# A change to a kernel

A Trainium2 kernel in raw Bass. Each change is traced through the code before it is run; then its result is given, and at the end why.

## The inputs

From the reference program:

~~~python
kernel_name = 'mk_prb_d1_jaxref_r8_18aa20'
~~~

The reference program's inputs, by name, type and shape:

~~~text
L0_attn_x: float32 [2, 1024, 256]
L0_attn_wq_down: float32 [256, 192]
L0_attn_wq_nope: float32 [192, 2048]
L0_attn_wq_rope: float32 [192, 1024]
L0_attn_wkv_down: float32 [256, 64]
L0_attn_wv_up: float32 [64, 3072]
L0_attn_wk_nope: float32 [64, 2048]
L0_attn_wk_rope: float32 [64, 1024]
L0_attn_wo: float32 [3072, 256]
L0_ffn_gate_w: float32 [32, 256]
L0_ffn_w_gate_proj: float32 [32, 96, 256]
L0_ffn_w_up_proj: float32 [32, 96, 256]
L0_ffn_w_down_proj: float32 [32, 256, 96]
~~~

## The kernel

This version passes the check below. Parts that the changes do not touch are left out, as marked.

~~~python
import numpy as np
import concourse.bass as bass
import concourse.mybir as mybir
from contextlib import ExitStack
F32 = mybir.dt.float32
F32R = mybir.dt.float32r
ALU = mybir.AluOpType
ACT = mybir.ActivationFunctionType
AXX, AXXY = mybir.AxisListType.X, mybir.AxisListType.XY
B, T, C = 2, 1024, 256
N = B * T
H, DN, DR = 16, 128, 64
D = DN + DR
QR, KVR = 192, 64
E, I, TOPK = 32, 96, 8
P = 128
NT = N // P
CH = 512
NCH = N // CH
TPC = CH // P
# ... lines 21 to 26 left out
def ge(engine, semaphore, value):
    if not isinstance(value, int) or value > 0:
        engine.wait_ge(semaphore, value)
def tensors(nc, ctx, specs):
    return [ctx.enter_context(nc.sbuf_tensor(name, shape, dt)) for name, shape, dt in specs]
def fold_nope(nc, raw_a, out):
    qn = raw_a[:, 0:512].rearrange("p (e n) -> p e n", e=2)
    kn = raw_a[:, 512:640].rearrange("p (e n) -> p e n", e=2)
    for part in range(2):
        for at, e in ((0, 1), (64, 0)):
            mm = nc.tensor.matmul(out[:, part * P + at:part * P + at + 64], qn[:, e, part * P:(part + 1) * P],
                                  kn[:, e, :], start=True, stop=True)
    return mm
def prepare(nc, d, keep):
    ctx = ExitStack()
    with ctx:
        ident = keep["ident"]
        x, xn, wl, wkg, stats, mv, var, std, rinv, tmp = tensors(nc, ctx, [
            ("x", [P, NT, C], F32), ("xn", [P, NT, C], F32),
            ("wl", [P, 2, 3 * P], F32), ("wkg", [P, 2, KVR + E], F32),
            ("stats", [P, NT, 6], F32), ("mv", [P, NT, 2], F32), ("var", [P, NT], F32), ("std", [P, NT], F32),
            ("rinv", [P, NT], F32), ("rtmp", [P, NT], F32)])
        xT, = tensors(nc, ctx, [("xT", [P, 2, N], F32)])
        ps_t = [[ctx.enter_context(nc.psum_tensor(f"ps_t{h}{k}", [P, CH], F32)) for k in range(2)] for h in range(2)]
        ps_l = [ctx.enter_context(nc.psum_tensor(f"ps_l{k}", [P, CH], F32)) for k in range(3)]
        ps_n = ctx.enter_context(nc.psum_tensor("ps_n", [P, CH], F32))
# ... lines 53 to 59 stand in the diff
        hi_copied, lo_done, ahead_loaded, xT_stored = sem("hi_copied"), sem("lo_done"), sem("ahead_loaded"), sem("xT_stored")
        misc_ready, rope_in, rope_sin, rope_sum, hi_done, latent_lo, rope_lo = (
            keep[n] for n in ("misc_ready", "rope_in", "rope_sin", "rope_sum", "hi_done", "latent_lo", "rope_lo"))
        t1, qhi, qlo, khi = keep["t1"], keep["qhi0"], keep["qlo0"], keep["khi"][0]
        sh = keep["xtf"][:, :, :].rearrange("p k (g c) -> p (k g) c", c=CH)
        first_banks = {"QR0": ps_t[0][1], "KR0": ps_t[1][0], "QL0": ps_t[1][1]}
        block = ctx.enter_context(nc.Block())
        xv = d["x"].rearrange("(n p) c -> p n c", p=P)
        @block.sync
        def _(sp):
            for g in range(NCH):
                sp.dma_start(x[:, g * TPC:(g + 1) * TPC, :], xv[:, g * TPC:(g + 1) * TPC, :]).then_inc(x_loaded[g], 16)
                if g == 0:
                    sp.dma_start(wl[:, :, :], d["wl"]).then_inc(weights_loaded, 16)
                if g == 1:
                    sp.dma_start(wkg[:, :, :], d["wkg"]).then_inc(wkg_loaded, 16)
                if g == 2:
                    sp.dma_start(keep["raw_a"][:, :], d["a"][0]).then_inc(a_first_loaded, 16)
# ... lines 78 to 89 stand in the diff
            def normalise(g):
                tiles = range(g * TPC, (g + 1) * TPC)
                q = slice(g * TPC, (g + 1) * TPC)
                dve.wait_ge(x_loaded[g], 16)
                for t in tiles:
                    nc.vector.bn_stats(stats[:, t, :], x[:, t, :]).then_inc(stats_done, 1)
                dve.wait_ge(stats_done, TPC * (g + 1))
                for t in tiles:
                    nc.vector.bn_aggr(mv[:, t, :], stats[:, t, :]).then_inc(aggregated, 1)
                dve.wait_ge(aggregated, TPC * (g + 1))
                nc.vector.tensor_scalar(var[:, q], mv[:, q, 1], EPS, None, ALU.add).then_inc(norm_step, 1)
# ... lines 101 to 103 left out
                nc.vector.tensor_tensor(tmp[:, q], rinv[:, q], rinv[:, q], ALU.mult).then_inc(norm_step, 1)
                dve.wait_ge(norm_step, 6 * g + 3)
                nc.vector.tensor_tensor(tmp[:, q], tmp[:, q], var[:, q], ALU.mult).then_inc(norm_step, 1)
                dve.wait_ge(norm_step, 6 * g + 4)
                nc.vector.tensor_scalar(tmp[:, q], tmp[:, q], -0.5, 1.5, ALU.mult, ALU.add).then_inc(norm_step, 1)
# ... lines 109 to 129 left out
            def split_first_weights():
                dve.wait_ge(a_first_loaded, 16)
                raw = keep["raw_a"][:, 640:1024]
# ... lines 133 to 138 left out
            def rotate_first():
# ... lines 140 to 144 left out
                for n in range(2):
                    dve.wait_ge(rope_in, 2 * n + 2)
                    nc.vector.tensor_tensor(sh[:, n, :], sh[:, n, :], keep["sinv"][:, 0:CH], ALU.mult).then_inc(rope_sin, 1)
                for n in range(2):
                    dve.wait_ge(rope_sin, n + 1)
                    nc.vector.tensor_tensor(t1[:, n, :], t1[:, n, :], sh[:, n, :], ALU.add).then_inc(rope_sum, 1)
            def first_latent_low():
                ps = first_banks["QL0"]
                dve.wait_ge(hi_done, 2)
                nc.vector.tensor_tensor(qlo[1][0:64, 0:CH], ps[0:64, :], qhi[1][0:64, 0:CH].bitcast(F32), ALU.subtract).then_inc(latent_lo, 1)
                nc.vector.tensor_tensor(qlo[0][64:P, 0:CH], ps[64:P, :], qhi[0][64:P, 0:CH].bitcast(F32), ALU.subtract).then_inc(latent_lo, 1)
# ... lines 156 to 162 left out
            low_parts(2)
            rotate_first()
            first_latent_low()
# ... lines 166 to 173 stand in the diff
                nc.gpsimd.tensor_tensor(qlo[e][rows, 0:CH], t1[rows, 0, :], qhi[e][rows, 0:CH].bitcast(F32), ALU.subtract).then_inc(rope_lo, 1)
            pool.wait_ge(rope_lo, 2)
        @block.scalar
        def _(act):
            act.dma_start(ident[:, :], d["ident"]).then_inc(ident_loaded, 16)
# ... lines 179 to 181 left out
            def take_xT(g):
                act.wait_ge(transposed, 2 * TPC * (g + 1))
                for k in range(2):
                    nc.scalar.activation(xT[:, k, g * CH:(g + 1) * CH], ps_t[g % 2][k][:, :], ACT.Copy).then_inc(xT_ready, 1)
# ... lines 186 to 204 left out
            def first_latent_hi():
                act.wait_ge(misc_ready, 3)
                ps = first_banks["QL0"]
                nc.scalar.activation(qhi[1][0:64, 0:CH], ps[0:64, :], ACT.Copy).then_inc(hi_done, 1)
                nc.scalar.activation(qhi[0][64:P, 0:CH], ps[64:P, :], ACT.Copy).then_inc(hi_done, 1)
            def first_rope_hi(n):
                to = khi if n else qhi
# ... lines 212 to 242 left out
        def _(pe):
# ... lines 244 to 251 left out
            def latents(g):
                s = slice(g * CH, (g + 1) * CH)
                pe.wait_ge(xT_ready, 2 * (g + 1))
                for m, lows in ((2, 3), (0, 4), (1, 5)):
                    ge(pe, lo_done, 5 * (g - 1) + lows if g else 0)
                    ge(pe, hi_copied, 7 * (g - 1) + lows if g else 0)
                    for k in range(2):
                        mm = nc.tensor.matmul(ps_l[m][:, :], wl[:, k, m * P:(m + 1) * P], xT[:, k, s], start=k == 0, stop=k == 1)
                    mm.then_inc(latent_ready, 1)
            def natural(g):
                ge(pe, hi_copied, 7 * g)
                for j in range(TPC):
                    for k in range(2):
                        mm = nc.tensor.matmul(ps_n[:, j * (KVR + E):(j + 1) * (KVR + E)], xT[:, k, (g * TPC + j) * P:(g * TPC + j + 1) * P],
                                              wkg[:, k, :], start=k == 0, stop=k == 1)
                mm.then_inc(natural_ready, 1)
            def project_first():
# ... lines 269 to 273 left out
                for name, passes in (
# ... lines 275 to 277 left out
                    for n, (w, moving) in enumerate(passes):
                        mm = nc.tensor.matmul(first_banks[name][:, :], w, moving, start=n == 0, stop=n == len(passes) - 1)
# ... lines 280 to 291 left out
            fold_nope(nc, keep["raw_a"], ps_t[0][0]).then_inc(folded, 1)
# ... lines 293 to 298 left out
ROUND = 1024
UNITS = ROUND // CH
SLOTS = 3
# ... lines 302 to 307 stand in the diff
        source = d["wT"][bass.ds(turn * TURN_EXPERTS + expert, 1), :].broadcast_to([end - first, ROUND])
        sp.dma_start(to[first:end, :], source).then_inc(loaded, 16)
ROUTED = 16 * 2
TILES = T // P
# ... lines 312 to 315 left out
def misc_order(first=False, last=False):
# ... lines 317 to 365 left out
U = 2 * TILES
# ... lines 367 to 370 left out
def attend(nc, d, keep):
    ctx = ExitStack()
    with ctx:
        khi, klo, kvn = keep["khi"], keep["klo"], keep["kvn"]
        qhi, qlo = ([keep[f"q{w}0"], [ctx.enter_context(nc.sbuf_tensor(f"q{w}1{e}", [P, T], F32R)) for e in range(2)]] for w in ("hi", "lo"))
        cosv, sinv, ident, raw_a, raw_b = (keep[n] for n in ("cosv", "sinv", "ident", "raw_a", "raw_b"))
        causal, rhi, rlo, lhi, llo = (keep[n] for n in ("causal", "rhi", "rlo", "lhi", "llo"))
        rest, shifted, top, total = tensors(nc, ctx, [
            ("rest", [P, NT, E], F32), ("shifted", [P, NT, E], F32), ("top", [P, NT, 8], F32), ("total", [P, NT], F32)])
        logits, w2 = keep["logits"], keep["w2"]
        bhi, blo = tensors(nc, ctx, [("bhi", [P, 256], F32R), ("blo", [P, 256], F32R)])
        sh = keep["xtf"][:, :, :].rearrange("p k (g c) -> p (k g) c", c=CH)
        t1 = keep["t1"]
        rec, on, ohi, olo = tensors(nc, ctx, [
            ("rec", [P, CH], F32), ("on", [P, CH], F32), ("ohi", [P, CH], F32R), ("olo", [P, CH], F32R)])
        wst = t1[0:E, :, :].rearrange("p g c -> p (g c)")
        prob = [[ctx.enter_context(nc.sbuf_tensor(f"prob{par}{e}", [P, (TILES - 1 + par) * P], F32)) for e in range(2)] for par in range(2)]
        pt = [ctx.enter_context(nc.sbuf_tensor(f"pt{par}", [P, 2, TILES - 1 + par, P], F32)) for par in range(2)]
# ... lines 389 to 395 stand in the diff
        def bank_of(b, name):
            if b is None:
                return start_banks[name]
            return ps_s[SPARE[name]][:, 1, :] if name in SPARE else ps_x
        sem = lambda name: ctx.enter_context(nc.semaphore(name))
        a_loaded, b_loaded = sem("a_loaded"), sem("b_loaded")
        route_step, route_exp = sem("route_step"), sem("route_exp")
        scores_ready, max_done, exp_done, pv_done = sem("scores_ready"), sem("max_done"), sem("exp_done"), sem("pv_done")
        turned, copied = [sem(f"turned{x}") for x in range(2)], [sem(f"copied{x}") for x in range(2)]
        misc_ready = keep["misc_ready"]
        a_split, b_split = keep["a_split"], sem("b_split")
        w_rows, w_stored = sem("w_rows"), sem("w_stored")
        rope_in, rope_sin, rope_sum, hi_done, latent_lo, rope_lo = (
            keep[n] for n in ("rope_in", "rope_sin", "rope_sum", "hi_done", "latent_lo", "rope_lo"))
        linv_done, widened, rec_copied, on_done, ohi_done, olo_done, y_added = (sem("linv_done"), sem("widened"), sem("rec_copied"), sem("on_done"),
                                                                       sem("ohi_done"), sem("olo_done"), sem("y_added"))
# ... lines 412 to 462 left out
        def _(pe):
            def side(i, b, name, products):
                held = None if b is None else misc_predecessor(i, b, name)
# ... lines 466 to 471 left out
            def fold_b(i, b):
# ... lines 473 to 475 left out
                def products(out):
                    for e in range(2):
                        for h in range(2):
                            mm = nc.tensor.matmul(out[64 * e:64 * e + 64, 0:C], vt[:, e, h, :], wo[:, e, h, :], start=h == 0, stop=h == 1)
                    return mm
                side(i, b, "B", products)
            def project(i, b, name, p, to_b):
# ... lines 483 to 492 left out
                def products(out):
                    for n, (w, x) in enumerate(passes):
                        mm = nc.tensor.matmul(out[:, :], w, x, start=n == 0, stop=n == len(passes) - 1)
                    return mm
                side(i, b, name, products)
            def scores(i, b, t, e, half):
# ... lines 499 to 508 left out
                if t == TPC and half == 1:
                    held = ("KR1" if e else "QR1") if not is_last(i, b) else "W1" if e else "W3"
# ... lines 511 to 517 left out
                mm = nc.tensor.matmul(out[:, 0:width], qlo[b][e][:, q], khi[b][e][:, kk], start=False, stop=True, skip_group_check=True)
                if diagonal:
                    mm.then_inc(scores_ready, 1)
            def turn(s, t, e, g):
# ... lines 522 to 525 left out
                for at, j in enumerate(groups_of(t)[g]):
                    mm = nc.tensor.transpose(ps_t[x][:, at * P:(at + 1) * P], prob[t % 2][e][:, j * P:(j + 1) * P], ident[:, :])
                mm.then_inc(turned[x], 1)
            def values(s, b, t):
# ... lines 530 to 535 left out
                at = slice(t % TPC * P, (t % TPC + 1) * P)
                for j in range(t + 1):
                    for e in range(2):
                        mm = nc.tensor.matmul(ps_o[64 * e:64 * e + 64, at], kvn[:, b * 8 + j, :], pt[t % 2][:, e, j, :], start=j == 0, stop=j == t)
                        if j == t:
                            mm.then_inc(pv_done, 1)
            def turn_weights(i, b, name):
                g = int(name[1])
                pe.wait_ge(route_step, 2 * NT + 6)
                def products(out):
                    for j in range(TPC):
                        mm = nc.tensor.transpose(out[0:E, j * P:(j + 1) * P], w2[:, g * TPC + j, :], ident[:, :])
                    return mm
                side(i, b, name, products)
            def spread(out):
                for t in range(TPC):
                    mm = nc.tensor.transpose(out[:, t * P:(t + 1) * P], rec[:, t * P:(t + 1) * P], ident[:, :])
                return mm
            def reciprocals(i, b, name, s, c):
# ... lines 555 to 564 stand in the diff
                side(i, b, name, lambda out: out_products(out, m))
            def body(i):
                for b in range(B):
                    s = i * 2 + b
# ... lines 569 to 650 left out
                project(0, None, name, 0, 0)
            pairs_loop(pe, body)
            s, t = 2 * PAIRS - 1, TILES - 1
# ... lines 654 to 665 stand in the diff
        @block.scalar
        def _(act):
            def exponent(s, t, e):
                u = s * U + 2 * t + e
                act.wait_ge(max_done, u + 1)
                before, old = (s, t - 2) if t >= 2 else (s - 1, t + TILES - 2)
                taken = before * TURNS_PER_S + turns_before(old) + 1
                if old >= TPC:
                    ge(act, turned[1], taken + e)
# ... lines 675 to 678 left out
                nc.scalar.activation(prob[t % 2][e][:, 0:len(halves) * width].rearrange("p (h k) -> p h k", k=width),
                                     ps_s[e][:, 0:len(halves), 0:width], ACT.Exp, bias=nm[:, e:e + 1], scale=-1.0,
                                     accum_out=lsum[:, t // TPC, t % TPC, e:e + 1]).then_inc(exp_done, 1)
# ... lines 682 to 697 left out
            def latent_hi(i, b, c, to_b):
                act.wait_ge(misc_ready, misc(i, b, f"QL{c}") + 1)
                ps = bank_of(b, f"QL{c}")
# ... lines 701 to 703 left out
            def rope_hi(s, c, to_b, which=(0, 1)):
                cs = slice(c * CH, (c + 1) * CH)
                for k in which:
                    g, to = 2 * c + k, khi if k else qhi
# ... lines 708 to 710 left out
            def out_hi(s, c, last_y):
# ... lines 712 to 714 left out
                nc.scalar.activation(ohi[:, :], on[:, :], ACT.Copy).then_inc(ohi_done, 1)
            def store_turned(i, b, g):
                act.wait_ge(misc_ready, misc(i, b, f"W{g}") + 1)
                act.wait_ge(rope_lo, 8 * B * PAIRS)
                nc.scalar.activation(wst[:, g * CH:(g + 1) * CH], bank_of(b, f"W{g}")[0:E, :], ACT.Copy).then_inc(w_rows, 1)
            def body(i):
                for b in range(B):
                    s = i * 2 + b
                    earlier = b == 1 or not is_first(i)
                    more = not is_last(i, b)
                    for t in range(TILES):
# ... lines 726 to 729 left out
                        if t == 2 and earlier:
                            last = misc(i, 0, "Y1") if b else misc(i, 0, "QR0") - 1
                            out_hi(s - 1, 1, last)
# ... lines 733 to 738 stand in the diff
                            take_turned(sp, tp, 0, 0)
                        if t == TPC + 1:
                            take_reciprocals(misc(i, b, "L0"), bank_of(b, "L0"))
                        if t == TPC:
                            widen(s, 0)
                        if more and t == TILES - 1:
                            rope_hi(s + 1, 1, 1 - b, (0, 1) if is_last(i) else (0,))
                        if more and t == 2:
# ... lines 747 to 754 left out
                        if more and t in (TPC - 1, TPC):
                            rope_hi(s + 1, 0, 1 - b, (t - TPC + 1,))
                        if earlier and t == 0 and more:
# ... lines 758 to 769 stand in the diff
                            act.wait_ge(route_step, NT + 1)
                            nc.scalar.activation(shifted[:, :, :], shifted[:, :, :], ACT.Exp).then_inc(route_exp, 1)
            latent_hi(0, None, 1, 0)
            pairs_loop(act, body)
            s, t = 2 * PAIRS - 1, TILES - 1
# ... lines 775 to 780 left out
        def _(dve):
            def rope_products(i, b, name, s):
                c = int(name[2])
                g = 2 * c + (name[0] == "K")
                ps = bank_of(b, name)
# ... lines 786 to 789 left out
            def latent_low(i, b, c, s, to_b):
                ps = bank_of(b, f"QL{c}")
# ... lines 792 to 818 left out
            def take_turned(s, t, e, g):
# ... lines 820 to 823 left out
                nc.vector.tensor_copy(pt[t % 2][:, e, blocks[0]:blocks[-1] + 1, :].rearrange("p j q -> p (j q)"),
                                      ps_t[1][:, 0:len(blocks) * P]).then_inc(copied[1], 1)
            def invert(s, c):
                dve.wait_ge(exp_done, s * U + (c + 1) * 2 * TPC)
                ge(dve, rec_copied, s * 2 + c - 1)
                nc.vector.reciprocal(linv[:, c, :, :], lsum[:, c, :, :]).then_inc(linv_done, 1)
            def normalise(s, c):
                dve.wait_ge(rec_copied, s * 2 + c + 1)
                dve.wait_ge(pv_done, 2 * (s * TILES + (c + 1) * TPC))
                ge(dve, olo_done, s * 2 + c)
                nc.vector.tensor_tensor(on[:, :], ps_o[:, :], rec[:, :], ALU.mult).then_inc(on_done, 1)
# ... lines 835 to 842 stand in the diff
                    nc.vector.tensor_tensor(klo[0][e][rows, 0:CH], t1[rows, 1, :], khi[0][e][rows, 0:CH].bitcast(F32),
                                            ALU.subtract).then_inc(rope_lo, 1)
            def body(i):
                for b in range(B):
                    s = i * 2 + b
                    earlier = b == 1 or not is_first(i)
                    more = not is_last(i, b)
                    for t in range(TILES):
# ... lines 851 to 892 left out
                        if t == 1 and earlier:
                            normalise(s - 1, 1)
                        if t == TILES - 1:
# ... lines 896 to 901 stand in the diff
                            route_weights()
            def route_choice(part):
                if part == 0:
                    for t in range(NT):
                        nc.vector.max(top[:, t, :], logits[:, t, :]).then_inc(route_step, 1)
                elif part == 1:
                    dve.wait_ge(route_step, NT)
                    nc.vector.tensor_tensor(shifted[:, :, :], logits[:, :, :], top[:, :, 0:1].broadcast_to([P, NT, E]),
                                            ALU.subtract).then_inc(route_step, 1)
# ... lines 911 to 913 left out
            def route_weights():
                dve.wait_ge(route_step, 2 * NT + 1)
                nc.vector.tensor_tensor(rest[:, :, :], rest[:, :, :], logits[:, :, :], ALU.not_equal).then_inc(route_step, 1)
                dve.wait_ge(route_step, 2 * NT + 2)
                dve.wait_ge(route_exp, 1)
                nc.vector.tensor_tensor(rest[:, :, :], rest[:, :, :], shifted[:, :, :], ALU.mult).then_inc(route_step, 1)
                dve.wait_ge(route_step, 2 * NT + 3)
                nc.vector.tensor_reduce(out=total[:, :], in_=rest[:, :, :], axis=AXX, op=ALU.add).then_inc(route_step, 1)
                dve.wait_ge(route_step, 2 * NT + 4)
                nc.vector.reciprocal(total[:, :], total[:, :]).then_inc(route_step, 1)
                dve.wait_ge(route_step, 2 * NT + 5)
                nc.vector.tensor_tensor(w2[:, :, :], rest[:, :, :], total[:, :].rearrange("p (n o) -> p n o", o=1).broadcast_to([P, NT, E]),
                                        ALU.mult).then_inc(route_step, 1)
# ... lines 927 to 930 left out
                body(i)
            s, t = 2 * PAIRS - 1, TILES - 1
            n = BEFORE_LAST + len(LAST)
# ... lines 934 to 941 stand in the diff
            for m, ps in enumerate((ps_x, ps_t[0])):
                add_out(n + 1 + m, ps, s, 1, 1, m)
        @block.gpsimd
        def _(pool):
            def rope_sum_of(s, g):
                c = g // 2
                pool.wait_ge(rope_in, s * 8 + 2 * g + 2)
                nc.gpsimd.tensor_tensor(sh[:, g, :], sh[:, g, :], sinv[:, c * CH:(c + 1) * CH], ALU.mult).then_inc(rope_sin, 1)
                pool.wait_ge(rope_sin, s * 4 + g + 1)
                nc.gpsimd.tensor_tensor(t1[:, g, :], t1[:, g, :], sh[:, g, :], ALU.add).then_inc(rope_sum, 1)
# ... lines 952 to 967 left out
            def body(i):
                for b in range(B):
                    s = i * 2 + b
                    earlier = b == 1 or not is_first(i)
                    more = not is_last(i, b)
# ... lines 973 to 981 left out
                    else:
                        for k in range(2):
                            pool.wait_ge(keep["x_hi"], k + 1)
                            nc.gpsimd.tensor_tensor(keep["xlo"][k][:, 0:ROUND], keep["xtf"][:, k, :],
                                                    keep["xhi"][k][:, 0:ROUND].bitcast(F32), ALU.subtract).then_inc(keep["x_lo"], 1)
# ... lines 987 to 995 left out
            pairs_loop(pool, body)
def mix(nc, d, keep, out):
    ctx = ExitStack()
# ... lines 999 to 1029 stand in the diff
            with engine.Fori(1, IT // SLOTS) as i:
                body(i)
        @block.sync
        def _(sp):
            for q in range(2, SLOTS):
                sp.dma_start(raw[q], d["e"][q]).then_inc(w_loaded[q], 16)
            for q in range(1, SLOTS):
                load_routing(sp, d, routing[q], q, 0, routing_loaded[q])
            for r in range(ROUNDS):
                def body(i):
                    for q in range(SLOTS):
                        sp.wait_ge(expert_lo, i * SLOTS + (r * IT + q + 1))
                        sp.dma_start(raw[q], d["e"][i * SLOTS + (q + SLOTS)]).then_inc(w_loaded[q], 16)
                        if not isinstance(i, int) or r or q:
                            before = (q - 1) % SLOTS
                            sp.wait_ge(gated, i * (SLOTS * UNITS) + (r * UR + q * UNITS))
                            load_routing(sp, d, routing[before], before, i + (r * (IT // SLOTS) + (q > 0)), routing_loaded[before])
# ... lines 1047 to 1063 stand in the diff
        @block.tensor
        def _(pe):
            def down(r, i, q, c, first):
# ... lines 1067 to 1086 stand in the diff
                    for q in range(SLOTS):
                        for c in range(UNITS):
                            n = i * (SLOTS * UNITS) + (r * UR + q * UNITS + c)
# ... lines 1090 to 1105 stand in the diff
                                down(r, i, q - 1, UNITS - 1, isinstance(i, int) and q == 1)
                            elif not isinstance(i, int):
# ... lines 1108 to 1120 stand in the diff
                act.wait_ge(x_loaded, 16 * (r + 1))
                for k in range(2):
                    nc.scalar.activation(xhi[k][:, r * ROUND:(r + 1) * ROUND], xtf[:, k, :], ACT.Copy).then_inc(x_hi, 1)
            def split_weights(turn, q, n):
                act.wait_ge(w_loaded[q], turn * 16 + 16)
                ge(act, down_done, n * UNITS - UNITS * (SLOTS - 1))
                nc.scalar.activation(whi[q], raw[q], ACT.Copy).then_inc(expert_hi, 1)
            for r in range(ROUNDS):
                def body(i):
                    for q in range(SLOTS):
                        for c in range(UNITS):
# ... lines 1132 to 1138 stand in the diff
                            nc.scalar.activation(hh[:, c, :], hf[:, c, :], ACT.Copy).then_inc(h_hi, 1)
                    if isinstance(i, int) and r + 1 < ROUNDS:
                        split_x(r + 1)
                tiles_loop(act, body)
        @block.vector
        def _(dve):
            def split_x(r):
                for k in range(2):
                    dve.wait_ge(x_hi, 2 * r + k + 1)
                    at = slice(r * ROUND, (r + 1) * ROUND)
                    nc.vector.tensor_tensor(xlo[k][:, at], xtf[:, k, :], xhi[k][:, at].bitcast(F32), ALU.subtract).then_inc(x_lo, 1)
# ... lines 1150 to 1162 stand in the diff
                        for c in range(UNITS):
                            n = i * (SLOTS * UNITS) + (r * UR + q * UNITS + c)
                            dve.wait_ge(silu_done, n + 1)
                            dve.wait_ge(routing_loaded[q], i * ROUTED + (r * (IT // SLOTS) + 1) * ROUTED)
                            nc.vector.tensor_tensor(gs[:, c, :], gs[:, c, :], routing[q][:, c * CH:(c + 1) * CH], ALU.mult).then_inc(gated, 1)
# ... lines 1168 to 1189 stand in the diff
                def body(i):
                    for q in range(SLOTS):
                        for c in range(UNITS):
                            n = i * (SLOTS * UNITS) + (r * UR + q * UNITS + c)
                            pool.wait_ge(h_hi, n + 1)
                            ge(pool, down_done, n - 1)
                            nc.gpsimd.tensor_tensor(hl[:, c, :], hf[:, c, :], hh[:, c, :].bitcast(F32), ALU.subtract).then_inc(h_lo, 1)
                tiles_loop(pool, body)
def build(nc, d, out):
# ... lines 1199 to 1205 stand in the diff
            keep[name] = ctx.enter_context(nc.sbuf_tensor(name, shape, dt))
        keep["xhi"], keep["xlo"] = (keep["q1hi"], keep["q1lo"]), (keep["q2"], keep["kv"])
        keep["routing"] = [keep["sinv"][:, 0:ROUND]]
# ... lines 1209 to 1215 stand in the diff
        with ExitStack() as inner:
            for name, shape, dt in (("kvn", [P, NT, KVR], F32), ("logits", [P, NT, E], F32),
                                    ("causal", [P, T], F32), ("raw_b", [96, 1280], F32),
                                    ("rhi", [P, 384], F32R), ("rlo", [P, 384], F32R), ("lhi", [P, 256], F32R), ("llo", [P, 256], F32R)):
                keep[name] = inner.enter_context(nc.sbuf_tensor(name, shape, dt))
            for w in ("khi", "klo"):
                keep[w] = [[keep["keys0"][:, 2 * (w == "klo") + e, :] for e in range(2)]]
                keep[w] += [[inner.enter_context(nc.sbuf_tensor(f"{w}{b}{e}", [P, T], F32R)) for e in range(2)] for b in range(1, B)]
            keep["a_split"] = inner.enter_context(nc.semaphore("a_split"))
            keep["causal_loaded"] = inner.enter_context(nc.semaphore("causal_loaded"))
            for w in ("qhi", "qlo"):
                keep[w + "0"] = [inner.enter_context(nc.sbuf_tensor(f"{w}0{e}", [P, T], F32R)) for e in range(2)]
# ... lines 1228 to 1233 stand in the diff
    g = {k: np.asarray(v) for k, v in inputs.items()}
    wqd, wkvd = g["L0_attn_wq_down"], g["L0_attn_wkv_down"]
    wl = np.concatenate([wqd, wqd[:, P:], wkvd, wkvd], axis=1)
    wkg = np.concatenate([wkvd, g["L0_ffn_gate_w"].T], axis=1)
# ... lines 1238 to 1275 left out
def kernel(**inputs):
# ... lines 1277 to 1281 left out
    d["xT"] = nc.dram_tensor("xT_scratch", [P, 2, N], F32, kind="Internal").ap()
# ... lines 1283 to 1287 left out
~~~

## The check

Each version is built for the chip and then run in the instruction-level simulator with its race detector on. The run must end, and the outputs must be finite and agree with the reference within bounds. A version can fail by a data race, a semaphore race, a deadlock, NaN or inf, wrong values, a read of memory that it has not written, or a refusal by the build. The simulator fills memory that was never written with NaN and refuses most reads of bytes that still belong to an earlier tile.

## Change 1, to the kernel above

~~~diff
--- before.py
+++ after.py
@@ -53,7 +53,7 @@
         sem = lambda name: ctx.enter_context(nc.semaphore(name))
         x_loaded = [sem(f"x_loaded{g}") for g in range(NCH)]
         wkg_loaded, a_first_loaded, tables_loaded = sem("wkg_loaded"), sem("a_first_loaded"), sem("tables_loaded")
-        y_zeroed, ident_loaded, folded = sem("y_zeroed"), sem("ident_loaded"), sem("folded")
+        y_loaded, ident_loaded, folded = sem("y_loaded"), sem("ident_loaded"), sem("folded")
         weights_loaded, stats_done, aggregated, norm_step = sem("weights_loaded"), sem("stats_done"), sem("aggregated"), sem("norm_step")
         std_done, normed, transposed, xT_ready = sem("std_done"), sem("normed"), sem("transposed"), sem("xT_ready")
         latent_ready, natural_ready = sem("latent_ready"), sem("natural_ready")
@@ -78,12 +78,14 @@
             for name, to in (("cos", keep["cosv"]), ("sin", keep["sinv"])):
                 sp.dma_start(to[:, :], d[name]).then_inc(tables_loaded, 16)
             sp.dma_start(keep["raw_b"][:, :], d["b"][0]).then_inc(ahead_loaded, 16)
+            sp.dma_start(keep["yacc"][:, :, :], xv).then_inc(y_loaded, 16)
             sp.dma_start(keep["causal"][:, :], d["mask"]).then_inc(keep["causal_loaded"], 16)
             for g in range(NCH):
                 sp.wait_ge(xT_ready, 2 * (g + 1))
                 sp.dma_start(d["xT"][:, :, g * CH:(g + 1) * CH], xT[:, :, g * CH:(g + 1) * CH]).then_inc(xT_stored, 16)
             sp.wait_ge(xT_stored, 16 * NCH)
             sp.wait_ge(ahead_loaded, 16)
+            sp.wait_ge(y_loaded, 16)
             sp.wait_ge(keep["causal_loaded"], 16)
         @block.vector
         def _(dve):
@@ -166,8 +168,6 @@
             low_parts(3)
         @block.gpsimd
         def _(pool):
-            nc.gpsimd.memset(keep["yacc"][:, :, :], 0.0).then_inc(y_zeroed, 1)
-            pool.wait_ge(y_zeroed, 1)
             pool.wait_ge(hi_done, 4)
             for e, rows in ((0, slice(0, 64)), (1, slice(64, P))):
                 ge(pool, rope_lo, e)
@@ -302,6 +302,14 @@
 UP_AT, DOWN_AT, TW = C, 2 * C, 3 * C
 TURN_EXPERTS = SLOTS * P // I
 assert TURN_EXPERTS * I == SLOTS * P and IT % SLOTS == 0
+def gate_or_up(nc, keep, out, q, tokens, w0):
+    whi, wlo, xhi, xlo = keep["whi"][q], keep["wlo"][q], keep["xhi"], keep["xlo"]
+    for k in range(2):
+        cols = slice(w0 + k * P, w0 + (k + 1) * P)
+        nc.tensor.matmul(out[:, :], whi[:, cols], xhi[k][:, tokens], start=k == 0, stop=False)
+        nc.tensor.matmul(out[:, :], whi[:, cols], xlo[k][:, tokens], start=False, stop=False)
+        mm = nc.tensor.matmul(out[:, :], wlo[:, cols], xhi[k][:, tokens], start=False, stop=k == 1)
+    return mm
 def load_routing(sp, d, to, slot, turn, loaded):
     for expert in range(slot * P // I, (slot * P + P - 1) // I + 1):
         first, end = max(0, expert * I - slot * P), min(P, (expert + 1) * I - slot * P)
@@ -389,7 +397,7 @@
         nm, lsum, linv = tensors(nc, ctx, [("nm", [P, 2], F32), ("lsum", [P, 2, TPC, 2], F32), ("linv", [P, 2, TPC, 2], F32)])
         yacc = keep["yacc"]
         bank = lambda name: ctx.enter_context(nc.psum_tensor(name, [P, CH], F32))
-        ps_s = [ctx.enter_context(nc.psum_tensor(f"ps_s{e}", [P, 2, CH], F32)) for e in range(2)]
+        ps_s = keep["ps_s"]
         ps_t = [bank(f"ps_t{x}") for x in range(2)]
         ps_o, ps_x = bank("ps_o"), bank("ps_x")
         start_banks = {"QR1": ps_s[0][:, 1, :], "KR1": ps_s[1][:, 1, :], "QL1": ps_o}
@@ -555,10 +563,12 @@
                 pe.wait_ge(widened, s * 2 + c + 1)
                 side(i, b, name, spread)
             def out_products(out, m):
-                cols = slice(m * P, (m + 1) * P)
-                nc.tensor.matmul(out[:, :], bhi[:, cols], ohi[:, :], start=True, stop=False)
-                nc.tensor.matmul(out[:, :], bhi[:, cols], olo[:, :], start=False, stop=False)
-                return nc.tensor.matmul(out[:, :], blo[:, cols], ohi[:, :], start=False, stop=True)
+                for h in range(2):
+                    tokens, cols = slice((2 * m + h) * P, (2 * m + h + 1) * P), slice(h * C, (h + 1) * C)
+                    nc.tensor.matmul(out[:, cols], ohi[:, tokens], bhi[:, :], start=True, stop=False)
+                    nc.tensor.matmul(out[:, cols], ohi[:, tokens], blo[:, :], start=False, stop=False)
+                    mm = nc.tensor.matmul(out[:, cols], olo[:, tokens], bhi[:, :], start=False, stop=True)
+                return mm
             def project_out(i, b, name, s, c, m):
                 pe.wait_ge(b_split, i * 2 + 2 if name[1] != "p" or b else i * 2)
                 pe.wait_ge(olo_done, s * 2 + c + 1)
@@ -654,12 +664,19 @@
             for g in range(2):
                 turn(s, t, 0, g)
             values(s, 1, t - 1)
+            pe.wait_ge(keep["x_lo"], 2)
+            pe.wait_ge(keep["expert_lo"], 1)
+            pe.wait_ge(exp_done, s * U + 2 * t + 1)
+            gate_or_up(nc, keep, ps_s[0][:, 0, :], 0, slice(0, CH), 0).then_inc(keep["gate_ready"], 1)
             for g in range(2):
                 turn(s, t, 1, g)
             pe.wait_ge(widened, s * 2 + 2)
             pe.wait_ge(y_added, s * 4 + 2)
             spread(ps_x).then_inc(misc_ready, 1)
+            gate_or_up(nc, keep, ps_s[0][:, 1, :], 0, slice(0, CH), UP_AT).then_inc(keep["up_ready"], 1)
             values(s, 1, t)
+            gate_or_up(nc, keep, ps_s[1][:, 0, :], 0, slice(CH, 2 * CH), 0).then_inc(keep["gate_ready"], 1)
+            gate_or_up(nc, keep, ps_s[1][:, 1, :], 0, slice(CH, 2 * CH), UP_AT).then_inc(keep["up_ready"], 1)
             pe.wait_ge(olo_done, 2 * s + 2)
             for m, out in enumerate((ps_x, ps_t[0])):
                 out_products(out, m).then_inc(misc_ready, 1)
@@ -733,6 +750,8 @@
                         if more and t == TPC + 2:
                             latent_hi(i, b, 1, 1 - b)
                         exponent(s, t, 0)
+                        if not more and t == 3:
+                            store_turned(i, b, t)
                         if t == 1 and earlier:
                             take_reciprocals(misc(i, b, "Lp"), bank_of(b, "Lp"))
                         if has and t == 1:
@@ -758,12 +777,12 @@
                             rope_hi(s, 1, b, (1,))
                         if not earlier and t == 1:
                             rope_hi(0, 1, 0)
-                        if not more and t < 4:
+                        if not more and t < 3:
                             store_turned(i, b, t)
                         if not more and t in (4, 5):
                             act.wait_ge(keep["xT_loaded"], 16)
                             nc.scalar.activation(keep["xhi"][t - 4][:, 0:ROUND], keep["xtf"][:, t - 4, :], ACT.Copy).then_inc(keep["x_hi"], 1)
-                        if not more and t == TILES - 1:
+                        if not more and t == TPC + 2:
                             act.wait_ge(keep["w_loaded"][0], 16)
                             nc.scalar.activation(keep["whi"][0], keep["raw"][0], ACT.Copy).then_inc(keep["expert_hi"], 1)
                         if t == TILES - 1 and is_first(i) and b == 0:
@@ -835,8 +854,9 @@
             def add_out(n, ps, s, b, c, m):
                 dve.wait_ge(misc_ready, n + 1)
                 ge(dve, y_added, s * 4 + 2 * c + m - 4)
-                at = slice(b * T + c * CH, b * T + (c + 1) * CH)
-                nc.vector.tensor_tensor(yacc[:, m, at], yacc[:, m, at], ps[:, :], ALU.add).then_inc(y_added, 1)
+                first = (b * T + c * CH) // P + 2 * m
+                held = yacc[:, first:first + 2, :].rearrange("p t c -> p (t c)")
+                nc.vector.tensor_tensor(held, held, ps[:, :], ALU.add).then_inc(y_added, 1)
             def first_keys_low():
                 for e, rows in ((0, slice(0, 64)), (1, slice(64, P))):
                     dve.wait_ge(hi_done, 6)
@@ -896,6 +916,9 @@
                             add_out(misc(i, b, "Y1"), ps_x, s, b, 0, 1)
                         if not earlier and t == 0:
                             latent_low(0, None, 1, 0, 0)
+                        if not more and t == TILES - 1:
+                            dve.wait_ge(keep["expert_hi"], 1)
+                            nc.vector.tensor_tensor(keep["wlo"][0], keep["raw"][0], keep["whi"][0].bitcast(F32), ALU.subtract).then_inc(keep["expert_lo"], 1)
                         if is_first(i) and b == 0 and t in (5, 6, 7):
                             route_choice(t - 5)
                         if is_first(i) and b == 1 and t == 5:
@@ -934,8 +957,6 @@
             invert(s, 1)
             take_turned(s, t, 0, 1)
             take_turned(s, t, 1, 1)
-            dve.wait_ge(keep["expert_hi"], 1)
-            nc.vector.tensor_tensor(keep["wlo"][0], keep["raw"][0], keep["whi"][0].bitcast(F32), ALU.subtract).then_inc(keep["expert_lo"], 1)
             normalise(s, 1)
             dve.wait_ge(ohi_done, s * 2 + 2)
             nc.vector.tensor_tensor(olo[:, :], on[:, :], ohi[:, :].bitcast(F32), ALU.subtract).then_inc(olo_done, 1)
@@ -999,31 +1020,28 @@
     with ctx:
         yacc, w2, ident = keep["yacc"], keep["w2"], keep["ident"]
         xtf, xhi, xlo = (keep[name] for name in ("xtf", "xhi", "xlo"))
-        raw, whi, wlo, routing = (list(keep[name]) for name in ("raw", "whi", "wlo", "routing"))
+        raw, whi, wlo, routing = (keep[name] for name in ("raw", "whi", "wlo", "routing"))
         for held, name, width, dt in ((raw, "raw", TW, F32), (whi, "whi", TW, F32R), (wlo, "wlo", TW, F32R),
                                       (routing, "routing", ROUND, F32)):
             for q in range(len(held), SLOTS):
                 held.append(ctx.enter_context(nc.sbuf_tensor(f"{name}{q}", [P, width], dt))[:, :])
-        xres, yout = tensors(nc, ctx, [
-            ("xres", [P, NT, C], F32), ("yout", [P, NT, C], F32)])
         gs, hf, hh, hl = tensors(nc, ctx, [
             ("gs", [P, 2, CH], F32), ("hf", [P, 2, CH], F32), ("hh", [P, 2, CH], F32R), ("hl", [P, 2, CH], F32R)])
         bank = lambda name: ctx.enter_context(nc.psum_tensor(name, [P, CH], F32))
-        ps_y = [[bank(f"ps_y{m}{c}") for c in range(UNITS)] for m in range(2)]
-        ps_g, ps_u, ps_t = bank("ps_g"), bank("ps_u"), [bank(f"ps_tr{k}") for k in range(2)]
+        ps_g, ps_u = ([keep["ps_s"][c][:, k, :] for c in range(UNITS)] for k in range(2))
+        ps_y = [[bank(f"ps_y{c}{k}") for k in range(2)] for c in range(UNITS)]
         sem = lambda name: ctx.enter_context(nc.semaphore(name))
-        x_loaded, res_loaded, w_loaded = keep["xT_loaded"], sem("res_loaded"), keep["w_loaded"]
+        x_loaded, w_loaded = keep["xT_loaded"], keep["w_loaded"]
         routing_loaded = keep["routing_loaded"]
         x_hi, x_lo, expert_hi, expert_lo = (keep[n] for n in ("x_hi", "x_lo", "expert_hi", "expert_lo"))
         gate_ready, up_ready, silu_done, gated, h_done, h_hi, h_lo, down_done = (
-            sem("gate_ready"), sem("up_ready"), sem("silu_done"), sem("gated"), sem("h_done"),
+            keep["gate_ready"], keep["up_ready"], sem("silu_done"), sem("gated"), sem("h_done"),
             sem("h_hi"), sem("h_lo"), sem("down_done"))
-        y_summed, y_transposed, y_final, stored = sem("y_summed"), sem("y_transposed"), sem("y_final"), sem("stored")
+        y_summed, stored = sem("y_summed"), sem("stored")
         block = ctx.enter_context(nc.Block())
         UR = IT * UNITS
         ROUNDS = N // ROUND
         TR = ROUND // P
-        xv = d["x"].rearrange("(n p) c -> p n c", p=P)
         ov = out.rearrange("(n p) c -> p n c", p=P)
         def tiles_loop(engine, body):
             body(0)
@@ -1047,17 +1065,15 @@
                     if isinstance(i, int) and r + 1 < ROUNDS:
                         sp.wait_ge(x_lo, 2 * (r + 1))
                         sp.dma_start(xtf[:, :, :], d["xT"][:, :, (r + 1) * ROUND:(r + 2) * ROUND]).then_inc(x_loaded, 16)
-                        sp.dma_start(xres[:, :, :], xv).then_inc(res_loaded, 16)
                     if isinstance(i, int) and r:
-                        sp.wait_ge(y_final, r * TR)
-                        sp.dma_start(ov[:, (r - 1) * TR:r * TR, :], yout[:, (r - 1) * TR:r * TR, :]).then_inc(stored, 16)
+                        sp.wait_ge(y_summed, r * 4)
+                        sp.dma_start(ov[:, (r - 1) * TR:r * TR, :], yacc[:, (r - 1) * TR:r * TR, :]).then_inc(stored, 16)
                 tiles_loop(sp, body)
-            at = (ROUNDS - 1) * TR
-            for half in range(2):
-                tiles = slice(at + half * (TR // 2), at + (half + 1) * (TR // 2))
-                sp.wait_ge(y_final, tiles.stop)
-                sp.dma_start(ov[:, tiles, :], yout[:, tiles, :]).then_inc(stored, 16)
-            sp.wait_ge(stored, 16 * (ROUNDS + 1))
+            for part in range(4):
+                at = (ROUNDS - 1) * TR + 2 * part
+                sp.wait_ge(y_summed, (ROUNDS - 1) * 4 + part + 1)
+                sp.dma_start(ov[:, at:at + 2, :], yacc[:, at:at + 2, :]).then_inc(stored, 16)
+            sp.wait_ge(stored, 16 * (ROUNDS + 3))
             for q in range(SLOTS):
                 sp.wait_ge(w_loaded[q], 16 * (1 + ROUNDS * (IT // SLOTS)))
                 sp.wait_ge(routing_loaded[q], ROUTED * ((q < SLOTS - 1) + ROUNDS * (IT // SLOTS)))
@@ -1067,20 +1083,13 @@
                 pe.wait_ge(h_lo, i * (SLOTS * UNITS) + (r * UR + q * UNITS + c + 1))
                 if first:
                     ge(pe, y_summed, (r - 1) * 4 + 2 * c + 2 if r else 0)
-                for m in range(2):
-                    cols = slice(DOWN_AT + m * P, DOWN_AT + (m + 1) * P)
-                    nc.tensor.matmul(ps_y[m][c][:, :], whi[q][:, cols], hh[:, c, :], start=first, stop=False, skip_group_check=True)
-                    nc.tensor.matmul(ps_y[m][c][:, :], whi[q][:, cols], hl[:, c, :], start=False, stop=False, skip_group_check=True)
-                    mm = nc.tensor.matmul(ps_y[m][c][:, :], wlo[q][:, cols], hh[:, c, :], start=False, stop=True, skip_group_check=True)
+                wide = slice(DOWN_AT, DOWN_AT + C)
+                for t in range(TPC):
+                    tokens, to = slice(t * P, (t + 1) * P), ps_y[c][t // 2][:, (t % 2) * C:(t % 2 + 1) * C]
+                    nc.tensor.matmul(to, hh[:, c, tokens], whi[q][:, wide], start=first and t % 2 == 0, stop=False, skip_group_check=True)
+                    nc.tensor.matmul(to, hh[:, c, tokens], wlo[q][:, wide], start=False, stop=False, skip_group_check=True)
+                    mm = nc.tensor.matmul(to, hl[:, c, tokens], whi[q][:, wide], start=False, stop=True, skip_group_check=True)
                 mm.then_inc(down_done, 1)
-            def turn_back(r, c):
-                pe.wait_ge(y_summed, r * 4 + 2 * c + 2)
-                for t in range(c * TPC, (c + 1) * TPC):
-                    ge(pe, y_final, r * TR + t - t % 2 - 2)
-                    for m in range(2):
-                        mm = nc.tensor.transpose(ps_t[t // 2 % 2][:, (t % 2) * C + m * P:(t % 2) * C + (m + 1) * P],
-                                                 yacc[:, m, r * ROUND + t * P:r * ROUND + (t + 1) * P], ident[:, :])
-                    mm.then_inc(y_transposed, 1)
             for r in range(ROUNDS):
                 pe.wait_ge(x_lo, 2 * r + 2)
                 def body(i):
@@ -1090,16 +1099,11 @@
                             tokens = slice((r * UNITS + c) * CH, (r * UNITS + c + 1) * CH)
                             if c == 0:
                                 pe.wait_ge(expert_lo, i * SLOTS + (r * IT + q + 1))
-                            ge(pe, silu_done, n)
-                            for out_ps, w0, done in ((ps_g, 0, gate_ready), (ps_u, UP_AT, up_ready)):
-                                if done is up_ready:
-                                    ge(pe, h_done, n)
-                                for k in range(2):
-                                    cols = slice(w0 + k * P, w0 + (k + 1) * P)
-                                    nc.tensor.matmul(out_ps[:, :], whi[q][:, cols], xhi[k][:, tokens], start=k == 0, stop=False)
-                                    nc.tensor.matmul(out_ps[:, :], whi[q][:, cols], xlo[k][:, tokens], start=False, stop=False)
-                                    mm = nc.tensor.matmul(out_ps[:, :], wlo[q][:, cols], xhi[k][:, tokens], start=False, stop=k == 1)
-                                mm.then_inc(done, 1)
+                            if not (isinstance(i, int) and r == 0 and q == 0):
+                                ge(pe, silu_done, n - 1)
+                                gate_or_up(nc, keep, ps_g[c], q, tokens, 0).then_inc(gate_ready, 1)
+                                ge(pe, h_done, n - 1)
+                                gate_or_up(nc, keep, ps_u[c], q, tokens, UP_AT).then_inc(up_ready, 1)
                             if c:
                                 down(r, i, q, c - 1, isinstance(i, int) and q == 0)
                             elif q:
@@ -1108,13 +1112,8 @@
                                 down(r, i - 1, SLOTS - 1, UNITS - 1, False)
                             elif r:
                                 down(r - 1, IT // SLOTS - 1, SLOTS - 1, UNITS - 1, False)
-                    if isinstance(i, int) and r:
-                        for c in range(UNITS):
-                            turn_back(r - 1, c)
                 tiles_loop(pe, body)
-            turn_back(ROUNDS - 1, 0)
             down(ROUNDS - 1, IT // SLOTS - 1, SLOTS - 1, UNITS - 1, False)
-            turn_back(ROUNDS - 1, 1)
         @block.scalar
         def _(act):
             def split_x(r):
@@ -1132,7 +1131,7 @@
                             n = i * (SLOTS * UNITS) + (r * UR + q * UNITS + c)
                             act.wait_ge(gate_ready, n + 1)
                             ge(act, h_done, n - 1)
-                            nc.scalar.activation(gs[:, c, :], ps_g[:, :], ACT.Silu).then_inc(silu_done, 1)
+                            nc.scalar.activation(gs[:, c, :], ps_g[c][:, :], ACT.Silu).then_inc(silu_done, 1)
                             if c == 0:
                                 split_weights(i + (r * (IT // SLOTS) + (q == SLOTS - 1)), (q + 1) % SLOTS, i * SLOTS + (r * IT + q + 1))
                             act.wait_ge(h_done, n + 1)
@@ -1150,13 +1149,12 @@
             def split_weights(q, n):
                 dve.wait_ge(expert_hi, n + 1)
                 nc.vector.tensor_tensor(wlo[q], raw[q], whi[q].bitcast(F32), ALU.subtract).then_inc(expert_lo, 1)
-            def add_residual(r, c):
-                dve.wait_ge(res_loaded, 16)
-                for t in range(c * TPC, (c + 1) * TPC, 2):
-                    dve.wait_ge(y_transposed, r * TR + t + 2)
-                    for h in range(2):
-                        n = r * TR + t + h
-                        nc.vector.tensor_tensor(yout[:, n, :], xres[:, n, :], ps_t[t // 2 % 2][:, h * C:(h + 1) * C], ALU.add).then_inc(y_final, 1)
+            def take_sums(r, c):
+                dve.wait_ge(down_done, (r + 1) * UR - (UNITS - 1 - c))
+                for k in range(2):
+                    at = r * TR + c * TPC + 2 * k
+                    held = yacc[:, at:at + 2, :].rearrange("p t c -> p (t c)")
+                    nc.vector.tensor_tensor(held, held, ps_y[c][k][:, :], ALU.add).then_inc(y_summed, 1)
             for r in range(ROUNDS):
                 def body(i):
                     for q in range(SLOTS):
@@ -1168,22 +1166,17 @@
                             dve.wait_ge(gated, n + 1)
                             dve.wait_ge(up_ready, n + 1)
                             ge(dve, h_lo, n - 1)
-                            nc.vector.tensor_tensor(hf[:, c, :], gs[:, c, :], ps_u[:, :], ALU.mult).then_inc(h_done, 1)
+                            nc.vector.tensor_tensor(hf[:, c, :], gs[:, c, :], ps_u[c][:, :], ALU.mult).then_inc(h_done, 1)
                             if c == 0:
                                 split_weights((q + 1) % SLOTS, i * SLOTS + (r * IT + q + 1))
+                            if isinstance(i, int) and r and q == 0 and c == 0:
+                                take_sums(r - 1, UNITS - 1)
                     if isinstance(i, int) and r + 1 < ROUNDS:
                         split_x(r + 1)
-                    if isinstance(i, int) and r:
-                        for c in range(UNITS):
-                            add_residual(r - 1, c)
                 tiles_loop(dve, body)
-                for c in range(UNITS):
-                    dve.wait_ge(down_done, (r + 1) * UR - (UNITS - 1 - c))
-                    for m in range(2):
-                        at = slice(r * ROUND + c * CH, r * ROUND + (c + 1) * CH)
-                        nc.vector.tensor_tensor(yacc[:, m, at], yacc[:, m, at], ps_y[m][c][:, :], ALU.add).then_inc(y_summed, 1)
-                    if r == ROUNDS - 1:
-                        add_residual(r, c)
+                take_sums(r, 0)
+                if r == ROUNDS - 1:
+                    take_sums(r, UNITS - 1)
         @block.gpsimd
         def _(pool):
             for r in range(ROUNDS):
@@ -1199,7 +1192,7 @@
     ctx = ExitStack()
     with ctx:
         keep = {}
-        for name, shape, dt in (("ident", [P, P], F32), ("w2", [P, NT, E], F32), ("yacc", [P, 2, N], F32),
+        for name, shape, dt in (("ident", [P, P], F32), ("w2", [P, NT, E], F32), ("yacc", [P, NT, C], F32),
                                 ("q1hi", [P, N], F32R), ("q1lo", [P, N], F32R), ("q2", [P, N], F32R), ("kv", [P, N], F32R),
                                 ("keys0", [P, 4, T], F32R), ("t1", [P, 4, CH], F32), ("xtf", [P, 2, ROUND], F32),
                                 ("cosv", [P, T], F32), ("sinv", [P, T], F32), ("raw_a", [P, 1024], F32)):
@@ -1209,7 +1202,7 @@
         keep["raw"] = [keep[name][:, 0:TW] for name in ("raw_a", "cosv")]
         keep["whi"], keep["wlo"] = [keep["keys0"][:, 2, 0:TW]], [keep["keys0"][:, 3, 0:TW]]
         assert T >= TW and T >= ROUND
-        for name in ("xT_loaded", "x_hi", "x_lo", "expert_hi", "expert_lo"):
+        for name in ("xT_loaded", "x_hi", "x_lo", "expert_hi", "expert_lo", "gate_ready", "up_ready"):
             keep[name] = ctx.enter_context(nc.semaphore(name))
         keep["routing_loaded"] = [ctx.enter_context(nc.semaphore(f"routing_loaded{q}")) for q in range(SLOTS)]
         keep["w_loaded"] = [ctx.enter_context(nc.semaphore(f"w_loaded{q}")) for q in range(SLOTS)]
@@ -1228,6 +1221,7 @@
             for name in ("misc_ready", "rope_in", "rope_sin", "rope_sum", "hi_done", "latent_lo", "rope_lo"):
                 keep[name] = inner.enter_context(nc.semaphore(name))
             prepare(nc, d, keep)
+            keep["ps_s"] = [ctx.enter_context(nc.psum_tensor(f"ps_s{e}", [P, 2, CH], F32)) for e in range(2)]
             attend(nc, d, keep)
         mix(nc, d, keep, out)
 def laid_out(inputs):
~~~

### Trace

1. The hunks in order.
 - prepare: `y_zeroed` becomes `y_loaded`; sync loads `keep["yacc"]` from `xv` and waits 16; the gpsimd memset and its wait go.
 - New `gate_or_up` uses whi, wlo, xhi, xlo.
 - attend: `ps_s` comes from keep; `out_products` swaps operands, output now token-major.
 - attend PE tail: four `gate_or_up` calls into the ps_s banks, waits on x_lo, expert_lo, exp_done.
 - attend ACT: store_turned(3) moves after `exponent(s, t, 0)`; the whi split moves from t=7 to t=TPC+2=6.
 - attend DVE: `add_out` layout; the wlo split moves from the tail to t=7.
 - mix: residual, transposes, ps_tr, y_final go; `take_sums` arrives; ps_g, ps_u are ps_s banks, doubled; keep lists lose `list()`; output is stored from yacc.
 - build: yacc is [P, NT, C]; gate_ready, up_ready join keep; ps_s is allocated in `ctx` between prepare and attend.

2. yacc load. NT=16, C=256, so [128,16,256] holds 4096 floats per partition, the same as [P,2,2048]. xv is "p n c", matching shapes. Sync waits `y_loaded` 16 before prepare's block ends, so add_out in attend reads written bytes. Does another prepare user share yacc's bytes? It is its own tensor in the outer context. The removed `pool.wait_ge(y_zeroed, 1)` guarded only the memset. The residual now arrives in yacc, replacing xres; closed.

3. PSUM count. In prepare: 4 + 3 + 1 = 8 banks, released at its exit. Then ps_s takes 2 tensors x 2 banks = 4 in the outer context, attend adds ps_t 2, ps_o, ps_x: 8. Mix: ps_s 4 plus ps_y 4 = 8. ps_s outlives attend because `ctx` is build's context. ExitStack nesting: `inner` was entered before ps_s and exits before `ctx`. Does a stack-style allocator object? ps_s is PSUM, whereas inner holds SBUF tensors and semaphores only, so PSUM itself nests: ps_s, then attend's banks. Closed.

4. out_products. It wants out[token, c] = sum over hd of o[hd, token] * B[hd, c]. lhsT = `ohi[:, tokens]` [128,128], rhs = `bhi[:, :]` [128,256], output cols h*256..+256. For m=0,h=0 tokens 0..127; m=1,h=1 tokens 384..511. Each h group starts with start=True in the same bank. The first group has finished when the second's start clears bits; the bank's data stays, as the Trainium skill's PSUM page says only bits are cleared. Product terms hi*hi, hi*lo, lo*hi match. add_out: first = (b*1024 + c*512)/128 + 2m, so b=1,c=1,m=1 gives 14, tiles 14..15, flattened [128,512] = h-major, c-minor: agrees with the bank. The y_added chain `s*4+2c+m-4`: the increment count is the same, and the four (c,m) pairs touch disjoint tiles within one s. Closed.

5. down and take_sums. to = `ps_y[c][t // 2][:, (t % 2)*C:...]`, lhsT hh[:, c, tokens] with contraction over the 128 intermediate rows, rhs whi[q][:, 512:768]. Start is `first and t % 2 == 0`. Does t=1 accumulate on stale data? The t=0 start clears the whole bank, so t=1's first matmul finds clear bits and overwrites. Next experts accumulate. `first` for c=0 is q==0 with i the int 0; for c=1 it is `isinstance(i, int) and q == 1`, when q-1=0. Good. The y_summed gate: (r-1)*4+2c+2; for r=1: c=0 needs 2, c=1 needs 4. take_sums order: after round 0 take_sums(0,0) gives 2; then in round 1 body(0), q==0 and c==0, take_sums(0,1) gives 4, waiting down_done UR.

6. Is there a deadlock in that? down(r-1,…,c=1) is issued by PE in round 1 after gate/up of q=0,c=0 (the `elif r` branch, i int, q=0, c=0). DVE reaches take_sums after hf of c=0 and split_weights. split_weights(1, …) waits expert_hi n+1, produced by ACT after silu of c=0 and `ge(act, down_done, n*UNITS - 4)` with n = IT+1: 2(IT+1)-4 = UR-2, available. PE's down needs h_lo UR, done from the old round. Then down(1,0,0,0) is issued after gate/up of c=1 and waits y_summed 2: already counted. Closed. take_sums(r,0) waits UR*(r+1)-1, reached when down c=0 of the last q is issued in the c=1 slot. Good. take_sums(last,1) waits the full count, after PE's final down.

7. Gate waits with doubled banks. For n: silu_done >= n-1 means bank c's previous user, n-2, is read; h_done n-1 means ps_u[c] of n-2 is read. For r=0,q=0 both are prefilled in attend, for tokens 0..511 into ps_s[0] banks 0 (gate), 1 (up), and 512..1023 into ps_s[1]. ps_g[c]=ps_s[c][:,0], ps_u[c]=ps_s[c][:,1]: agree. gate_ready reaches 2 and up_ready 2 in attend; mix n=0,1 wait 1, 2. Continuing n=2 increments to 3. The semaphores are never cleared in the printed lines, and are in the outer context. `if not (isinstance(i, int) and r == 0 and q == 0)` skips exactly these two. `down(0,0,0,0)` at c=1 still issues.

8. Prefill order in attend. PE waits x_lo 2, expert_lo 1, exp_done s*U+2t+1. U=16, t=7, s the last: exponent e=0 is unit 14, count s*16+15, which covers ACT reading ps_s[0]. The DVE max over ps_s[0] precedes max_done. But ps_s[0] bank 1 also serves spares, "W3"/"W1" as held in scores (`"W1" if e else "W3"`), which scores at t=4+ half 1 already waits on. Gate of ps_s[0] bank 0 and up of bank 1 follow. For ps_s[1], the e=1 exponent must be done: before them PE runs `turn(s,t,1,g)`, which transposes prob[1][1], written by exponent e=1; turn's exp_done wait is in lines left out, but it must precede reading prob. values(s,1,t) depends on the copied turns too. exp_done orders ps_s[1]; plausible.

9. Is W3's read of its bank ordered before scores? store_turned(3) now sits after `exponent(s,3,0)`, while before it sat late in t=3. w_rows counts remain in order 0,1,2,3: t<3 stores are at t=0..2, then t=3. misc_ready for W3 is waited inside; does PE issue W3 before scores needed for exponent(s,3,0)…? The store waits on PE's W3 position, whose slot in misc_order is left out. At t=3 the old place came after exponent(s,3,1) perhaps; now before it. For a cycle, W3 on PE would have to follow something needing exponent(s,3,1). PE slots after turns of unit (3,1) would do so; this deciding line is not printed. Its SPARE bank is ps_s[0] bank 1, and scores (4,0) half 1 waits for the store, so moving earlier looks intended to free it.

10. The whi split at t=6. whi[0] is keys0[:,2], wlo[0] keys0[:,3], that is klo[0][0], klo[0][1]: batch 0's keys. In the last iteration b=1, khi[1], klo[1] are used, so batch 0 keys are dead at t=6 of the last s. PE's last read of klo[0] was in scores of s-1, whose exp_done ACT had itself passed. raw[0] is raw_a[:,0:768]: w_loaded[0] covers it. wlo at DVE t=7 waits expert_hi 1; ACT issues it at t=6, before exponent(7). Does ACT at t=6 wait on something after DVE t=7? No printed line shows it. PE needs expert_lo in its tail, after values(s,1,t-1); DVE's t=7 body does not wait on anything after that gate: max for t=7 depends on scores(7), issued earlier. DVE then `invert`, take_turned(0,1) come in the tail. x_lo: pool computes after x_hi at t=4,5, count 2; closed.

11. Is the pool's xlo write safe against PE reads? xlo[0], xlo[1] are q2, kv, xhi q1hi, q1lo, and keep-owned by build; xT_loaded gating stays unchanged. In attend q/k tensors are separate. keep["whi"] must hold three entries by mix: `held.append` now mutates keep's lists, so `gate_or_up` in mix finds q=1,2. In attend q=0 exists. The comprehension yields lists: `keep["raw"]`, `keep["routing"]` are lists. PE write of ps_x by spread and up in a different bank pose no conflict.

12. Stores. For r=1, `y_summed` 4 then store tiles 0..7; last round writes yacc 8..15, disjoint. Final parts wait 5..8; stored total = 1 + 4 = 5 = ROUNDS+3. x_loaded keeps one increment per round; sync's removed res load drops only res_loaded. Race in y_summed? All increments are from DVE in order. yacc is written in attend by add_out and mix starts after attend's Block, closed.

13. SBUF shrinks: xres and yout, 32 KiB, go. Weighing: the riskiest new accesses are the ps_s prefill, closed by exp_done s*U+15 and by the turns of prob e=1, and the moved store_turned(3), whose placement rests on unseen order. Nothing printed fails, so the forecast is a pass.

Verdict before the run: it passes the check (chance of passing: 77 in 100).

### Result

The version passed the check.

## Why change 1 passed

A near version read memory that it had not written, or went out of bounds:

~~~text
RuntimeError: Attempt to read data for psum tensor ps_g0 (id: 15) accessed memory that's potentially conflicting with
  - ps_s0 (line 400, 
~~~

From that version to this one:

~~~diff
--- before.py
+++ after.py
@@ -398,5 +398,5 @@
         yacc = keep["yacc"]
         bank = lambda name: ctx.enter_context(nc.psum_tensor(name, [P, CH], F32))
-        ps_s = [ctx.enter_context(nc.psum_tensor(f"ps_s{e}", [P, 2, CH], F32)) for e in range(2)]
+        ps_s = keep["ps_s"]
         ps_t = [bank(f"ps_t{x}") for x in range(2)]
         ps_o, ps_x = bank("ps_o"), bank("ps_x")
@@ -1029,6 +1029,5 @@
             ("gs", [P, 2, CH], F32), ("hf", [P, 2, CH], F32), ("hh", [P, 2, CH], F32R), ("hl", [P, 2, CH], F32R)])
         bank = lambda name: ctx.enter_context(nc.psum_tensor(name, [P, CH], F32))
-        ps_gu = [[bank(f"ps_{name}{c}") for name in ("g", "u")] for c in range(UNITS)]
-        ps_g, ps_u = ([ps_gu[c][k] for c in range(UNITS)] for k in range(2))
+        ps_g, ps_u = ([keep["ps_s"][c][:, k, :] for c in range(UNITS)] for k in range(2))
         ps_y = [[bank(f"ps_y{c}{k}") for k in range(2)] for c in range(UNITS)]
         sem = lambda name: ctx.enter_context(nc.semaphore(name))
@@ -1223,4 +1222,5 @@
                 keep[name] = inner.enter_context(nc.semaphore(name))
             prepare(nc, d, keep)
+            keep["ps_s"] = [ctx.enter_context(nc.psum_tensor(f"ps_s{e}", [P, 2, CH], F32)) for e in range(2)]
             attend(nc, d, keep)
         mix(nc, d, keep, out)
~~~

The place that could most easily have broken is the handover of PSUM between two scopes. The PE tail in `attend` computes weight slot 0's gate and up into `ps_s`, and `mix` skips those products with `if not (isinstance(i, int) and r == 0 and q == 0)`. The first Silu in `mix` therefore reads a bank written before `mix` began.

This holds because one pair of tensors serves both. `keep["ps_s"]` is allocated in the outer `ctx` before `attend`, and `mix` takes `ps_g, ps_u = ([keep["ps_s"][c][:, k, :] ...` from it. Gate c is bank 0 of `ps_s[c]` and up c is bank 1, matching the four tail calls. `gate_ready` and `up_ready` also live in `keep`, and reach 2 each.

The near version allocated `ps_s` in `attend` and new `ps_g0`, `ps_u0` banks in `mix`. Its message says a read of `ps_g0` conflicts with `ps_s0`: the bytes still belonged to the earlier tensor. The rule that decides is the checker's, that most reads of bytes that still belong to an earlier tile are refused, this one among them. The reader was likely that first Silu; the message names no instruction. Whether the near version would give right numbers on a chip is not run.

In the tail, `pe.wait_ge(exp_done, s * U + 2 * t + 1)` keeps the first prefill behind the last exponent's read of `ps_s[0]`.

The trace in hindsight. The forecast was right. Steps 3 and 7 decided it: `ps_s` outlives `attend`, and banks and counts agree under one tensor. They did not state the ownership rule that the near version broke.

Step 8 has two false phrases. One is "scores at t=4+ half 1"; the printed test is `t == TPC and half == 1`, so t=4 alone. The other puts W1 on `ps_s[0]`; the printed `"W1" if e else "W3"` ties W1 to e=1, whose scores `exponent` reads from `ps_s[1]`. Its order for `ps_s[1]` rested on a left-out wait in `turn`. Printed lines support it: `invert(s, 1)` waits `exp_done` s*U+16, and PE waits `widened` s*2+2, though the lines joining them are left out.

Step 9 guessed the old place of `store_turned(3)` and PE's slot for W3. The pass shows no deadlock in the simulated run.

To carry over. When work is started in one scope and its PSUM result is read in the next, check that both use the same tensor, allocated in a scope that outlives both, and that bank and semaphore indices match on the two sides.
